# A change to a kernel

A Trainium2 kernel in Tile for eight cores. Each change is traced through the code before it is run; then its result is given, and at the end why.

## The inputs

From the reference program:

~~~python
kernel_name = 'mk_xattn_ffn_d1_seqx_r8_f7040b'
~~~

The reference program's inputs, by name, type and shape, before any split over the cores:

~~~text
x: bfloat16 [16, 128, 256]
ctx_2048: bfloat16 [16, 128, 256]
L0_xattn_Wq: bfloat16 [512, 256]
L0_xattn_Wk: bfloat16 [256, 64]
L0_xattn_Wv: bfloat16 [256, 64]
L0_xattn_Wsk: bfloat16 [256, 64]
L0_xattn_Wsv: bfloat16 [256, 64]
L0_xattn_Wo: bfloat16 [256, 256]
L0_ffn_w1: bfloat16 [1024, 256]
L0_ffn_w2: bfloat16 [256, 1024]
~~~

## The kernel

This version passes the check below.

~~~python
import ml_dtypes
import numpy as np
import concourse.bass as bass
import concourse.tile as tile
from concourse import mybir
ACT = mybir.ActivationFunctionType
ALU = mybir.AluOpType
ENG = mybir.EngineType
BF = mybir.dt.bfloat16
F16 = mybir.dt.float16
F32 = mybir.dt.float32
AX = mybir.AxisListType
EPS = 1e-5
MAGIC = 1536.0
NEG = -1.0e30
ALL = [list(range(8))]
def input_shard_spec():
    eight = ("core_a", "core_b", "hbm")
    return {
        "x": (eight, None, None),
        "ctx_2048": (eight, None, None),
        "L0_ffn_w1": (eight, None),
        "L0_ffn_w2": (None, eight),
    }
def _bias_table():
    kk = np.arange(32)[:, None]
    qq = np.arange(32)[None, :]
    def lane(delta, window):
        ok = (delta >= 0) & (delta < window)
        return delta, ok
    main = [lane(32 + qq - kk, 64), lane(32 + qq - kk, 32), lane(qq - kk, 64), lane(qq - kk, 32)]
    extra = [lane(qq - kk, 64), lane(qq - kk, 32), lane(64 + qq - kk, 64), lane(64 + qq - kk, 64)]
    out = np.zeros((128, 8, 3, 4, 32), np.float32)
    for h in range(32):
        slope = 2.0 ** (-8.0 * h / 32)
        for t, lanes in enumerate((main, main, extra)):
            for l, (delta, ok) in enumerate(lanes):
                r = 32 * ((l + (h // 4) % 2) % 4)
                out[r : r + 32, h // 4, t, h % 4] = np.where(ok, -slope * delta, NEG)
    return out.reshape(128, 3072).astype(ml_dtypes.bfloat16)
def kernel(tc, ins, outs):
    nc = tc.nc
    out = outs[0]
    x, ctxt = ins["x"], ins["ctx_2048"]
    bias_d = nc.inline_tensor(_bias_table(), name="bias_tab")
    ident_d = nc.inline_tensor(np.eye(128, dtype=np.float32).astype(ml_dtypes.bfloat16), name="ident_tab")
    gm = np.zeros((128, 4), np.float32)
    for p in range(128):
        gm[p, (p % 32) // 8] = 1.0 / np.sqrt(8.0)
    gmask_d = nc.inline_tensor(gm, name="gmask_tab")
    with (
        tc.sbuf_pool(name="const", bufs=1) as cp,
        tc.sbuf_pool(name="work", bufs=2) as wp,
        tc.sbuf_pool(name="pexp", bufs=4) as pp,
        tc.psum_pool(name="psum", bufs=1) as ps_pool,
    ):
        def bank(shape, dtype, name, b):
            return ps_pool.tile(shape, dtype, name=name, offset=2048 * b)
        xs = cp.tile([128, 2, 256], BF, name="xs")
        cs = cp.tile([128, 2, 256], BF, name="cs")
        wq = cp.tile([128, 4, 256], BF, name="wq")
        wk = cp.tile([128, 2, 2, 64], BF, name="wk")
        wv = cp.tile([128, 2, 2, 64], BF, name="wv")
        wo = cp.tile([128, 2, 256], BF, name="wo")
        woc = cp.tile([128, 2, 257], BF, name="woc")
        ws = cp.tile([128, 2, 256], BF, name="ws")
        bt = cp.tile([128, 8, 3, 128], BF, name="bt")
        idb = cp.tile([128, 128], BF, name="idb")
        idh = cp.tile([128, 128], F16, name="idh")
        gmask = cp.tile([128, 4], F32, name="gmask")
        mhalf = cp.tile([128, 4], F32, name="mhalf")
        ones = cp.tile([128, 128], F32, name="ones")
        warm = cp.tile([128, 512], BF, name="warm")
        dummy = cp.tile([128, 1], F32, name="dummy")
        wkx = cp.tile([128, 2, 2, 8, 4, 8], BF, name="wkx")
        vt = [cp.tile([128, 6, 8, 9], BF, name=f"vt{b}") for b in range(2)]
        atc = cp.tile([128, 2, 2, 128], BF, name="atc")
        atx = [cp.tile([128, 2, 128], BF, name=f"atx{b}") for b in range(2)]
        kt = [cp.tile([128, 2, 4, 2, 32], BF, name=f"kt{b}") for b in range(2)]
        kx = [cp.tile([128, 2, 3, 128], BF, name=f"kx{b}") for b in range(2)]
        qb = [cp.tile([128, 2, 4, 128], BF, name=f"qb{b}") for b in range(2)]
        pv = [bank([128, 4, 128], F32, f"pv{i}", 6 + i) for i in range(2)]
        ss = cp.tile([128, 2], F32, name="ss")
        rs = cp.tile([128, 8, 2], F32, name="rs")
        wt_mine = cp.tile([128, 4, 128], BF, name="wt_mine")
        wt = cp.tile([128, 8, 4, 128], BF, name="wt")
        mine = [cp.tile([128, 256], BF, name=f"mine{b}") for b in range(2)]
        ev = [cp.tile([128, 8, 256], BF, name=f"ev{b}") for b in range(2)]
        irms = cp.tile([128, 2], F32, name="irms")
        rms = cp.tile([128, 2], F32, name="rms")
        V, S, G, T = nc.vector, nc.scalar, nc.gpsimd, nc.tensor
        with (
            tc.manual_schedule(engines={ENG.PE, ENG.Activation, ENG.DVE, ENG.Pool, ENG.SP}),
            tc.collective(
                replica_groups=ALL, shared_outs=[rs[:], wt[:], ev[0][:], ev[1][:]], sems=4
            ) as cc,
        ):
            sem_ss, sem_wt, sem_0, sem_1 = cc.sems
            btv = bias_d[:, :].rearrange("p (h t c) -> p h t c", h=8, t=3)
            nc.sync.dma_start(out=xs[:], in_=x.rearrange("b t d -> t b d"))
            S.dma_start(out=cs[:], in_=ctxt.rearrange("b t d -> t b d"))
            nc.sync.dma_start(out=idb[:], in_=ident_d[:, :])
            S.dma_start(out=wk[:, 0], in_=ins["L0_xattn_Wsk"].rearrange("(k p) c -> p k c", p=128))
            nc.sync.dma_start(out=wk[:, 1], in_=ins["L0_xattn_Wk"].rearrange("(k p) c -> p k c", p=128))
            nc.sync.dma_start(out=wq[:], in_=ins["L0_xattn_Wq"].rearrange("(k p) c -> p k c", p=128))
            nc.sync.dma_start(out=gmask[:], in_=gmask_d[:, :])
            nc.sync.dma_start(out=bt[:, 0:2], in_=btv[:, 0:2])
            nc.sync.dma_start(out=ws[:, 0], in_=ins["L0_ffn_w1"][:, :])
            nc.sync.dma_start(
                out=ws[:, 1].rearrange("p (k f) -> p k f", k=2),
                in_=ins["L0_ffn_w2"].rearrange("(k p) f -> p k f", p=128),
            )
            nc.sync.dma_start(out=wv[:, 0], in_=ins["L0_xattn_Wsv"].rearrange("(k p) c -> p k c", p=128))
            nc.sync.dma_start(out=wv[:, 1], in_=ins["L0_xattn_Wv"].rearrange("(k p) c -> p k c", p=128))
            nc.sync.dma_start(out=bt[:, 2:8], in_=btv[:, 2:8])
            nc.sync.dma_start(out=wo[:], in_=ins["L0_xattn_Wo"].rearrange("(k p) c -> p k c", p=128))
            V.memset(warm[:].bitcast(F32), 0.0)
            V.memset(dummy[:], 0.0)
            for b in range(2):
                V.memset(pv[b][:], 0.0)
            S.activation(out=dummy[:], in_=dummy[:], func=ACT.Exp)
            G.memset(mhalf[:, 0:2], -0.5)
            G.memset(mhalf[:, 2:4], 0.5)
            G.memset(ones[:], 1.0)
            def init_v(b):
                G.memset(vt[b][:], 0.0)
                G.memset(vt[b][:, 0:3, :, 8:9], 1.0)
                for ty, lanes in ((3, (0, 1)), (4, (3,)), (5, (2,))):
                    for l in lanes:
                        G.memset(vt[b][32 * l : 32 * l + 32, ty, :, 8:9], 1.0)
            G.memset(kx[0][:], 0.0)
            init_v(0)
            def expand_k(s, eng):
                eng(
                    out=wkx[:, s].rearrange("p k h g d -> p (k h) g d"),
                    in_=wk[:, s].rearrange("p k (h d) -> p (k h) d", d=8).unsqueeze(2).broadcast_to([128, 16, 4, 8]),
                )
            expand_k(0, S.copy)
            def wake(n, bk):
                t = bank([128, 512], F32, f"wake{wake.n}", bk)
                wake.n += 1
                for _ in range(n):
                    T.matmul(t[:], warm[:, 0:128], warm[:], start=True, stop=True, skip_group_check=True)
            wake.n = 0
            wake(6, 2)
            mvs, ves, rstd, xn, xc = [], [], [], [], []
            for b in range(2):
                st = wp.tile([128, V.BN_STATS_DIM], F32, name=f"st{b}")
                mv = cp.tile([128, 3], F32, name=f"mv{b}")
                V.bn_stats(out=st[:], in_=xs[:, b])
                V.bn_aggr(out=mv[:, 0:2], in_=st[:])
                V.tensor_scalar(out=mv[:, 2:3], in0=mv[:, 1:2], scalar1=EPS, scalar2=None, op0=ALU.add)
                r = cp.tile([128, 1], F32, name=f"rstd{b}")
                G.tensor_tensor(out=r[:], in0=mv[:, 2:3], in1=mhalf[:, 0:1], op=ALU.pow)
                mvs.append(mv)
                rstd.append(r)
                xn.append(cp.tile([128, 256], BF, name=f"xn{b}"))
                xc.append(cp.tile([128, 256], F32, name=f"xc{b}"))
                if b == 0:
                    expand_k(1, G.tensor_copy)
            G.memset(kx[1][:], 0.0)
            init_v(1)
            tpc = bank([128, 4, 128], BF, "tpc", 4)
            for b in range(2):
                for c in range(2):
                    T.transpose(tpc[:, 2 * b + c], cs[:, b, c * 128 : c * 128 + 128], idb[:])
            S.copy(out=atc[:].rearrange("p b k t -> p (b k) t"), in_=tpc[:])
            wake(1, 2)
            def norm(b):
                V.tensor_scalar(
                    out=xn[b][:], in0=xs[:, b], scalar1=mvs[b][:, 0:1], scalar2=rstd[b][:, 0:1], op0=ALU.subtract, op1=ALU.mult
                )
                tp = bank([128, 2, 128], BF, f"tpx{b}", (5, 3)[b])
                for c in range(2):
                    T.transpose(tp[:, c], xn[b][:, c * 128 : c * 128 + 128], idb[:])
                V.tensor_copy(out=atx[b][:], in_=tp[:])
            def act(b, s, kc):
                return atc[:, b, kc] if s == 0 else atx[b][:, kc]
            kps, qps = {}, {}
            def proj_kq(b, ch):
                if b == 0 or ch == 0:
                    nch = 1 if b == 0 else 2
                    kt_ = bank([128, nch, 2, 128], F32, f"kp{b}{ch}", ((0, 4)[ch], 4)[b])
                    qt_ = bank([128, nch, 128], F32, f"qp{b}{ch}", ((1, 5)[ch], 5)[b])
                    for k in range(nch):
                        kps[b, ch + k] = kt_[:, k]
                        qps[b, ch + k] = qt_[:, k : k + 1]
                kp, qp = kps[b, ch], qps[b, ch]
                for s in range(2):
                    for kc in range(2):
                        T.matmul(
                            kp[:, s],
                            wkx[:, s, kc, 4 * ch : 4 * ch + 4].rearrange("p h g d -> p (h g d)"),
                            act(b, s, kc),
                            start=(kc == 0),
                            stop=(kc == 1),
                        )
                for kc in range(4):
                    T.matmul(
                        qp[:, 0], wq[:, kc, ch * 128 : ch * 128 + 128], act(b, kc // 2, kc % 2), start=(kc == 0), stop=(kc == 3)
                    )
            def evac_k(b, ch):
                S.copy(
                    out=kt[b][:, ch].rearrange("p c s k -> p s c k"),
                    in_=kps[b, ch].rearrange("p s (c k) -> p s c k", k=32),
                )
            def extra_k(b, chs):
                G.tensor_copy(out=kx[b][:, chs, 0, 0:64], in_=kt[b][:, chs, 0].rearrange("p h s k -> p h (s k)"))
                G.tensor_copy(out=kx[b][:, chs, 1, 96:128], in_=kt[b][:, chs, 0, 0])
                G.tensor_copy(out=kx[b][:, chs, 2, 64:96], in_=kt[b][:, chs, 1, 0])
            def evac_q(b, ch):
                V.tensor_tensor(
                    out=qb[b][:, ch],
                    in0=qps[b, ch].broadcast_to([128, 4, 128]),
                    in1=gmask[:].unsqueeze(2).broadcast_to([128, 4, 128]),
                    op=ALU.mult,
                )
            vps = {}
            def proj_v(b):
                vps[b] = vp = bank([128, 4, 64], F32, f"vp{b}", 5 - b)
                for i in range(4):
                    lanes = ((0, i), (1, i), (0, i + 1), (1, i + 1)) if i < 3 else ((0, 0), (1, 0), (0, 1), (0, 0))
                    for kc in range(2):
                        for l, (s, c) in enumerate(lanes):
                            T.matmul(
                                vp[32 * l : 32 * l + 32, i],
                                act(b, s, kc)[:, 32 * c : 32 * c + 32],
                                wv[:, s, kc],
                                start=(kc == 0),
                                stop=(kc == 1),
                                tile_position=(0, 32 * l),
                                skip_group_check=True,
                            )
            def evac_v(b):
                vp = vps[b]
                V.tensor_copy(out=vt[b][:, 0:3, :, 0:8], in_=vp[:, 0:3].rearrange("p i (h d) -> p i h d", d=8))
                for ty, l, n in ((3, 0, 2), (4, 3, 1), (5, 2, 1)):
                    r = slice(32 * l, 32 * l + 32 * n)
                    V.tensor_copy(out=vt[b][r, ty, :, 0:8], in_=vp[r, 3].rearrange("p (h d) -> p h d", d=8))
            pes = {}
            def scores(u):
                b, ch, jp = u // 4, (u // 2) % 2, u % 2
                ps = bank([128, 2, 512], F32, f"sc{u}", (2, 0)[u % 2])
                for jj in range(2):
                    hk = ch * 4 + jp * 2 + jj
                    for l in range(4):
                        k = 32 * ((l + jj) % 4)
                        src = bt[k : k + 32, hk]
                        T.matmul(
                            ps[32 * l : 32 * l + 32, jj],
                            idb[k : k + 32, k : k + 32],
                            bass.AP(src.tensor, src.offset, [src.ap[0], [128, 2], [128, 2], [1, 128]]),
                            start=True, stop=False, skip_group_check=True, tile_position=(k, 32 * l),
                        )
                for t in range(3):
                    for jj in range(2):
                        j = jp * 2 + jj
                        r = slice(32 * j, 32 * j + 32)
                        i = t + 1
                        T.matmul(
                            ps[:, jj, 128 * t : 128 * t + 128],
                            kt[b][r, ch, t : t + 2].rearrange("p c s k -> p (c s k)"),
                            qb[b][r, ch, :, 32 * i : 32 * i + 32],
                            start=False, stop=False, skip_group_check=True, tile_position=(32 * j, 0),
                        )
                for t, i in enumerate((0, 2, 3)):
                    for jj in range(2):
                        j = jp * 2 + jj
                        r = slice(32 * j, 32 * j + 32)
                        T.matmul(
                            ps[:, jj, 384:512],
                            kx[b][r, ch, t],
                            qb[b][r, ch, :, 32 * i : 32 * i + 32],
                            start=False, stop=(t == 2), skip_group_check=True, tile_position=(32 * j, 0),
                        )
                pe = pp.tile([128, 2, 4, 128], BF, name="pe")
                S.activation(
                    out=pe[:].rearrange("p a b c -> p (a b c)"), in_=ps[:].rearrange("p a b -> p (a b)"), func=ACT.Exp
                )
                pes[u] = pe
            def values(u0):
                b, ch = u0 // 4, (u0 // 2) % 2
                pvt = pv[ch]
                for t in range(6):
                    i = (1, 2, 3, 0, 2, 3)[t]
                    for j in range(4):
                        T.matmul(
                            pvt[32 * j : 32 * j + 9, i],
                            vt[b][:, t, ch * 4 + j],
                            pes[u0 + j // 2][:, j % 2, min(t, 3)],
                            start=(t == 0), stop=(t == 5), skip_group_check=True, tile_position=(0, 32 * j),
                        )
            ots = {}
            def finish_heads(b, ch):
                tq = wp.tile([128, 16, 32], F32, name="tq")
                V.transpose(out=tq[:].rearrange("p a b -> p (a b)"), in_=pv[ch][:].rearrange("p a b -> p (a b)"))
                rc = wp.tile([128, 16, 1], F32, name="rc")
                V.reciprocal(out=rc[:], in_=tq[:, :, 8:9])
                on = wp.tile([128, 16, 8], BF, name="on")
                V.tensor_tensor(out=on[:], in0=tq[:, :, 0:8], in1=rc[:].broadcast_to([128, 16, 8]), op=ALU.mult)
                ot = wp.tile([128, 128], BF, name=f"ot{ch}")
                V.transpose(out=ot[:], in_=on[:].rearrange("p a b -> p (a b)"))
                ots[b, ch] = ot
            def weights_sumsq():
                sq = wp.tile([128, 256], BF, name="sq")
                for w in range(2):
                    S.activation(out=sq[:], in_=ws[:, w], func=ACT.Square, accum_out=ss[:, w : w + 1])
                inc = cc.remote_dma_broadcast_einops(rs[:], ss[:], remote_sem=sem_ss, repeat="R p f -> S p R f")
                cc.wait_inc(sem_ss, inc, acquire=[rs[:]])
            ms = cp.tile([128, 2], F32, name="ms")
            def weights_scale():
                tot = wp.tile([128, 2], F32, name="tot")
                V.tensor_reduce(out=tot[:], in_=rs[:].rearrange("p r w -> p w r"), axis=AX.X, op=ALU.add)
                tp = bank([128, 2], F32, "wtot", 4)
                T.matmul(tp[:], ones[:], tot[:], start=True, stop=True)
                V.tensor_scalar(out=ms[:], in0=tp[:], scalar1=1.0 / (1024 * 256), scalar2=EPS, op0=ALU.mult, op1=ALU.max)
                G.tensor_tensor(out=rms[:], in0=ms[:], in1=mhalf[:, 0:2], op=ALU.pow)
            wf = cp.tile([128, 4, 128], F16, name="wf")
            def weights_quant():
                for w in range(2):
                    G.tensor_scalar(
                        out=wf[:, 2 * w : 2 * w + 2].rearrange("p a b -> p (a b)"), in0=ws[:, w],
                        scalar1=rms[:, w : w + 1], scalar2=MAGIC, op0=ALU.mult, op1=ALU.add,
                    )
                G.tensor_tensor(out=irms[:], in0=ms[:], in1=mhalf[:, 2:4], op=ALU.pow)
            def weights_share():
                tp = bank([128, 4, 128], F16, "wtr", 4)
                for c in range(4):
                    T.transpose(tp[:, c], wf[:, c], idh[:])
                wc = wp.tile([128, 4, 128], F16, name="wc")
                V.tensor_scalar(out=wc[:], in0=tp[:], scalar1=MAGIC + 1.0, scalar2=MAGIC - 1.0, op0=ALU.min, op1=ALU.max)
                V.tensor_scalar(out=wt_mine[:], in0=wc[:], scalar1=-MAGIC, scalar2=None, op0=ALU.add)
                inc = cc.remote_dma_broadcast_einops(
                    wt[:].rearrange("p r c f -> p r (c f)"), wt_mine[:].rearrange("p c f -> p (c f)"),
                    remote_sem=sem_wt, repeat="R p f -> S p R f",
                )
                cc.wait_inc(sem_wt, inc, acquire=[wt[:]])
            def center_wo():
                wsum = wp.tile([128, 2], F32, name="wsum")
                V.tensor_reduce(out=wsum[:], in_=wo[:], axis=AX.X, op=ALU.add)
                wneg = wp.tile([128, 2], F32, name="wneg")
                G.tensor_scalar(out=wneg[:], in0=wsum[:], scalar1=-1.0 / 256.0, scalar2=0.0, op0=ALU.mult, op1=ALU.add)
                for c in range(2):
                    G.tensor_scalar(
                        out=woc[:, c, 0:256], in0=wo[:, c], scalar1=wneg[:, c : c + 1], scalar2=1.0, op0=ALU.add, op1=ALU.mult
                    )
                    G.tensor_scalar(
                        out=woc[:, c, 256:257], in0=wneg[:, c : c + 1], scalar1=-1.0, scalar2=0.0, op0=ALU.mult, op1=ALU.add
                    )
            def center_x():
                for b in range(2):
                    nm = wp.tile([128, 1], F32, name="nm")
                    G.tensor_scalar(out=nm[:], in0=mvs[b][:, 0:1], scalar1=-1.0, scalar2=0.0, op0=ALU.mult, op1=ALU.add)
                    G.tensor_scalar(out=xc[b][:], in0=xs[:, b], scalar1=nm[:], scalar2=1.0, op0=ALU.add, op1=ALU.mult)
            st = [dict(), dict()]
            def ffn_a(b, bk):
                yp = bank([128, 257], F32, f"yp{b}", bk[0])
                for ch in range(2):
                    T.matmul(yp[:], ots[b, ch][:], woc[:, ch], start=(ch == 0), stop=(ch == 1))
                c = wp.tile([128, 256], F32, name="cx")
                sc = wp.tile([128, 4], F32, name="scal")
                V.tensor_tensor(out=c[:], in0=yp[:, 0:256], in1=xc[b][:], op=ALU.add)
                V.tensor_reduce(out=sc[:, 0:1], in_=c[:], axis=AX.X, op=ALU.max, apply_absolute_value=True)
                V.tensor_scalar(
                    out=sc[:, 1:2], in0=sc[:, 0:1], scalar1=float(EPS * np.sqrt(EPS)), scalar2=1.0 / 127.0, op0=ALU.max, op1=ALU.mult
                )
                V.reciprocal(out=sc[:, 2:3], in_=sc[:, 1:2])
                uq = wp.tile([128, 256], F16, name="uq")
                V.tensor_scalar(out=uq[:], in0=c[:], scalar1=sc[:, 2:3], scalar2=MAGIC, op0=ALU.mult, op1=ALU.add)
                tp = bank([128, 2, 128], F16, f"tpu{b}", bk[1])
                for k in range(2):
                    T.transpose(tp[:, k], uq[:, k * 128 : k * 128 + 128], idh[:])
                vs = wp.tile([128, 1], F32, name="vs")
                jk = wp.tile([128, 256], BF, name="jkv")
                S.activation(out=jk[:], in_=c[:], func=ACT.Square, accum_out=vs[:])
                m1 = wp.tile([128, 1], F32, name="m1")
                V.tensor_tensor(out=m1[:], in0=yp[:, 256:257], in1=mvs[b][:, 0:1], op=ALU.add)
                hs = wp.tile([128, 4], F32, name="hs")
                G.tensor_scalar(out=hs[:, 1:2], in0=vs[:], scalar1=1.0 / 256.0, scalar2=EPS, op0=ALU.mult, op1=ALU.add)
                G.tensor_tensor(out=hs[:, 2:3], in0=hs[:, 1:2], in1=mhalf[:, 0:1], op=ALU.pow)
                G.tensor_tensor(out=hs[:, 0:1], in0=sc[:, 1:2], in1=irms[:, 0:1], op=ALU.mult)
                G.tensor_tensor(out=hs[:, 3:4], in0=hs[:, 0:1], in1=hs[:, 2:3], op=ALU.mult)
                x1 = wp.tile([128, 256], F32, name="x1")
                G.tensor_scalar(out=x1[:], in0=c[:], scalar1=m1[:], scalar2=1.0, op0=ALU.add, op1=ALU.mult)
                st[b].update(x1=x1, hs=hs, tp=tp)
            def ffn_b(b, bk, eng):
                uqt = wp.tile([128, 2, 128], BF, name="uqt")
                if eng is V:
                    V.tensor_scalar(out=uqt[:], in0=st[b]["tp"][:], scalar1=-MAGIC, scalar2=None, op0=ALU.add)
                else:
                    S.activation(out=uqt[:], in_=st[b]["tp"][:], func=ACT.Copy, bias=-MAGIC)
                st[b]["hp"] = []
                for hf in range(2):
                    hp = bank([128, 512], F32, f"hp{b}{hf}", bk[hf])
                    for c in range(2):
                        T.matmul(hp[:], uqt[:, c], wt[:, 4 * hf : 4 * hf + 4, c], start=(c == 0), stop=(c == 1))
                    st[b]["hp"].append(hp)
            def gelu(b):
                hg = wp.tile([128, 1024], F32, name="hg")
                for hf in range(2):
                    S.activation(
                        out=hg[:, 512 * hf : 512 * hf + 512], in_=st[b]["hp"][hf][:], func=ACT.Gelu, scale=st[b]["hs"][:, 3:4]
                    )
                st[b]["hg"] = hg
            def absmax(b, fused):
                hg = st[b]["hg"]
                hm = wp.tile([128, 3], F32, name="hm")
                s2 = wp.tile([128, 3], F32, name="s2")
                if fused:
                    jk = wp.tile([128, 512], F32, name="jk")
                    V.tensor_tensor_reduce(
                        out=jk[:], in0=hg[:, 0:512], in1=hg[:, 512:1024], scale=1.0, scalar=EPS,
                        op0=ALU.abs_max, op1=ALU.max, accum_out=hm[:, 2:3],
                    )
                else:
                    for hf in range(2):
                        V.tensor_reduce(
                            out=hm[:, hf : hf + 1], in_=hg[:, 512 * hf : 512 * hf + 512], axis=AX.X, op=ALU.max,
                            apply_absolute_value=True,
                        )
                    V.tensor_scalar(out=hm[:, 2:3], in0=hm[:, 0:1], scalar1=hm[:, 1:2], scalar2=EPS, op0=ALU.max, op1=ALU.max)
                V.tensor_scalar(out=s2[:, 0:1], in0=hm[:, 2:3], scalar1=1.0 / 127.0, scalar2=None, op0=ALU.mult)
                V.reciprocal(out=s2[:, 1:2], in_=s2[:, 0:1])
                st[b]["s2"] = s2
            def requant(b, bk, parts):
                hg, s2 = st[b]["hg"], st[b]["s2"]
                hq = wp.tile([128, 1024], F16, name="hq")
                for eng, lo, hi in parts:
                    if eng is S:
                        S.activation(out=hq[:, lo:hi], in_=hg[:, lo:hi], func=ACT.Copy, scale=s2[:, 1:2], bias=MAGIC)
                    else:
                        eng.tensor_scalar(
                            out=hq[:, lo:hi], in0=hg[:, lo:hi], scalar1=s2[:, 1:2], scalar2=MAGIC, op0=ALU.mult, op1=ALU.add
                        )
                G.tensor_tensor(out=s2[:, 2:3], in0=s2[:, 0:1], in1=irms[:, 1:2], op=ALU.mult)
                tps = []
                for hf in range(2):
                    tp = bank([128, 4, 128], F16, f"tph{b}{hf}", bk[hf])
                    for f in range(4):
                        T.transpose(tp[:, f], hq[:, (4 * hf + f) * 128 : (4 * hf + f) * 128 + 128], idh[:])
                    tps.append(tp)
                st[b]["tps"] = tps
            def hq_evac(b, engs):
                st[b]["hqt"] = hqt = wp.tile([128, 8, 128], BF, name="hqt")
                for hf in range(2):
                    if engs[hf] is V:
                        V.tensor_scalar(
                            out=hqt[:, 4 * hf : 4 * hf + 4], in0=st[b]["tps"][hf][:], scalar1=-MAGIC, scalar2=None, op0=ALU.add
                        )
                    else:
                        S.activation(out=hqt[:, 4 * hf : 4 * hf + 4], in_=st[b]["tps"][hf][:], func=ACT.Copy, bias=-MAGIC)
            def ffn_c(b, bk):
                st[b]["fp"] = fp = bank([128, 256], F32, f"fp{b}", bk)
                for f in range(8):
                    T.matmul(fp[:], st[b]["hqt"][:, f], wt[:, f, 2:4], start=(f == 0), stop=(f == 7))
            def result(b):
                V.scalar_tensor_tensor(
                    out=mine[b][:], in0=st[b]["fp"][:], scalar=st[b]["s2"][:, 2:3], in1=st[b]["x1"][:], op0=ALU.mult, op1=ALU.add
                )
            ov = out.rearrange("(r b) t d -> b t r d", r=8)
            def send(b):
                sem = (sem_0, sem_1)[b]
                inc = cc.remote_dma_broadcast_einops(ev[b][:], mine[b][:], remote_sem=sem, repeat="R p f -> S p R f")
                cc.wait_inc(sem, inc, acquire=[ev[b][:]])
                nc.sync.dma_start(out=ov[b], in_=ev[b][:])
            norm(0)
            proj_kq(0, 0)
            norm(1)
            evac_k(0, 0)
            extra_k(0, slice(0, 1))
            evac_q(0, 0)
            proj_kq(0, 1)
            evac_k(0, 1)
            extra_k(0, slice(1, 2))
            evac_q(0, 1)
            weights_sumsq()
            scores(0)
            proj_kq(1, 0)
            proj_kq(1, 1)
            evac_k(1, 0)
            evac_k(1, 1)
            extra_k(1, slice(0, 2))
            scores(1)
            evac_q(1, 0)
            evac_q(1, 1)
            G.tensor_copy(out=idh[:], in_=idb[:])
            proj_v(0)
            proj_v(1)
            evac_v(0)
            scores(2)
            values(0)
            evac_v(1)
            scores(3)
            weights_scale()
            weights_quant()
            finish_heads(0, 0)
            scores(4)
            center_wo()
            weights_share()
            values(2)
            center_x()
            scores(5)
            finish_heads(0, 1)
            scores(6)
            values(4)
            ffn_a(0, (4, 5))
            finish_heads(1, 0)
            scores(7)
            ffn_b(0, (4, 5), V)
            values(6)
            gelu(0)
            finish_heads(1, 1)
            wake(2, 0)
            ffn_a(1, (0, 1))
            wake(1, 2)
            ffn_b(1, (2, 3), S)
            absmax(0, False)
            requant(0, (4, 5), ((G, 0, 512), (G, 512, 1024)))
            gelu(1)
            hq_evac(0, (S, S))
            wake(1, 2)
            ffn_c(0, 6)
            absmax(1, False)
            requant(1, (0, 1), ((V, 0, 512), (S, 512, 1024)))
            result(0)
            send(0)
            hq_evac(1, (V, S))
            ffn_c(1, 7)
            result(1)
            send(1)
~~~

## The check

Each version is built for the chip and then run in the instruction-level simulator with its race detector on. The run must end, and the outputs must be finite and agree with the reference within bounds. A version can fail by a data race, a semaphore race, a deadlock, NaN or inf, wrong values, a read of memory that it has not written, or a refusal by the build. The simulator fills memory that was never written with NaN and refuses most reads of bytes that still belong to an earlier tile. Tile gives a tile its slot at its first write; tiles of one tag take their slots in the order in which the code first writes them, while other ready work may be reordered; a deadlock over slots is found when the kernel is built.

## Change 1, to the kernel above

~~~diff
--- before.py
+++ after.py
@@ -79,7 +79,7 @@
         kt = [cp.tile([128, 2, 4, 2, 32], BF, name=f"kt{b}") for b in range(2)]
         kx = [cp.tile([128, 2, 3, 128], BF, name=f"kx{b}") for b in range(2)]
         qb = [cp.tile([128, 2, 4, 128], BF, name=f"qb{b}") for b in range(2)]
-        pv = [bank([128, 4, 128], F32, f"pv{i}", 6 + i) for i in range(2)]
+        pv = [bank([128, 4, 128], F32, "pv0", 6), None]
         ss = cp.tile([128, 2], F32, name="ss")
         rs = cp.tile([128, 8, 2], F32, name="rs")
         wt_mine = cp.tile([128, 4, 128], BF, name="wt_mine")
@@ -116,8 +116,7 @@
             nc.sync.dma_start(out=wo[:], in_=ins["L0_xattn_Wo"].rearrange("(k p) c -> p k c", p=128))
             V.memset(warm[:].bitcast(F32), 0.0)
             V.memset(dummy[:], 0.0)
-            for b in range(2):
-                V.memset(pv[b][:], 0.0)
+            V.memset(pv[0][:], 0.0)
             S.activation(out=dummy[:], in_=dummy[:], func=ACT.Exp)
             G.memset(mhalf[:, 0:2], -0.5)
             G.memset(mhalf[:, 2:4], 0.5)
@@ -180,8 +179,8 @@
             def proj_kq(b, ch):
                 if b == 0 or ch == 0:
                     nch = 1 if b == 0 else 2
-                    kt_ = bank([128, nch, 2, 128], F32, f"kp{b}{ch}", ((0, 4)[ch], 4)[b])
-                    qt_ = bank([128, nch, 128], F32, f"qp{b}{ch}", ((1, 5)[ch], 5)[b])
+                    kt_ = bank([128, nch, 2, 128], F32, f"kp{b}{ch}", ((0, 4)[ch], 7)[b])
+                    qt_ = bank([128, nch, 128], F32, f"qp{b}{ch}", ((1, 5)[ch], 4)[b])
                     for k in range(nch):
                         kps[b, ch + k] = kt_[:, k]
                         qps[b, ch + k] = qt_[:, k : k + 1]
@@ -324,7 +323,7 @@
                     )
                 G.tensor_tensor(out=irms[:], in0=ms[:], in1=mhalf[:, 2:4], op=ALU.pow)
             def weights_share():
-                tp = bank([128, 4, 128], F16, "wtr", 4)
+                tp = bank([128, 4, 128], F16, "wtr", 5)
                 for c in range(4):
                     T.transpose(tp[:, c], wf[:, c], idh[:])
                 wc = wp.tile([128, 4, 128], F16, name="wc")
@@ -474,56 +473,55 @@
             extra_k(0, slice(1, 2))
             evac_q(0, 1)
             weights_sumsq()
+            G.tensor_copy(out=idh[:], in_=idb[:])
             scores(0)
+            scores(1)
+            weights_scale()
+            proj_v(0)
+            evac_v(0)
+            weights_quant()
+            scores(2)
             proj_kq(1, 0)
             proj_kq(1, 1)
             evac_k(1, 0)
             evac_k(1, 1)
             extra_k(1, slice(0, 2))
-            scores(1)
             evac_q(1, 0)
             evac_q(1, 1)
-            G.tensor_copy(out=idh[:], in_=idb[:])
-            proj_v(0)
+            pv[1] = bank([128, 4, 128], F32, "pv1", 7)
+            scores(3)
+            weights_share()
+            center_wo()
+            center_x()
+            scores(4)
+            values(0)
             proj_v(1)
-            evac_v(0)
-            scores(2)
-            values(0)
             evac_v(1)
-            scores(3)
-            weights_scale()
-            weights_quant()
             finish_heads(0, 0)
-            scores(4)
-            center_wo()
-            weights_share()
+            scores(5)
             values(2)
-            center_x()
-            scores(5)
             finish_heads(0, 1)
             scores(6)
+            ffn_a(0, (4, 5))
             values(4)
-            ffn_a(0, (4, 5))
-            finish_heads(1, 0)
             scores(7)
             ffn_b(0, (4, 5), V)
+            finish_heads(1, 0)
             values(6)
             gelu(0)
             finish_heads(1, 1)
-            wake(2, 0)
+            wake(4, 0)
+            absmax(0, False)
             ffn_a(1, (0, 1))
-            wake(1, 2)
+            requant(0, (4, 5), ((G, 0, 512), (G, 512, 1024)))
             ffn_b(1, (2, 3), S)
-            absmax(0, False)
-            requant(0, (4, 5), ((G, 0, 512), (G, 512, 1024)))
+            hq_evac(0, (S, S))
             gelu(1)
-            hq_evac(0, (S, S))
-            wake(1, 2)
             ffn_c(0, 6)
             absmax(1, False)
-            requant(1, (0, 1), ((V, 0, 512), (S, 512, 1024)))
             result(0)
             send(0)
+            requant(1, (0, 1), ((V, 0, 512), (S, 512, 1024)))
             hq_evac(1, (V, S))
             ffn_c(1, 7)
             result(1)
~~~

### Trace

1. The hunks, in order.
 - `pv` becomes `[bank([128, 4, 128], F32, "pv0", 6), None]`, so pv1 has no tile at the start.
 - The loop `V.memset(pv[b][:], 0.0)` becomes `V.memset(pv[0][:], 0.0)`.
 - In `proj_kq`, for b=1, `kt_` moves from bank 4 to bank 7 and `qt_` from bank 5 to bank 4.
 - The "wtr" tile moves from bank 4 to bank 5.
 - The call list is reordered. `idh`, `scores(1)`, `weights_scale`, `proj_v(0)` and `scores(3)`, `scores(4)` come earlier; `values(0)` and `proj_v(1)` come later. `pv[1] = bank([128, 4, 128], F32, "pv1", 7)` is created after `evac_q(1, 1)`.
 - In the tail, `wake(2, 0)` becomes `wake(4, 0)`, both `wake(1, 2)` calls go, and `absmax(0)`, `requant(0)`, `hq_evac(0)` and `send(0)` come earlier.

2. The name `pv[1]`. `values` reads `pvt = pv[ch]` and `finish_heads` reads `pv[ch]` at call time. The first use with ch=1 is `values(2)`, since u0=2 gives (2//2)%2 = 1. It follows the assignment, so no `None` is indexed.

3. Bank 7 in time. Does kp10 collide with pv1? `kt_` for b=1 has shape [128, 2, 2, 128] F32: 512 words, 2048 bytes, the whole bank. `proj_kq(1, 0)` and `proj_kq(1, 1)` write all of it, and `S.copy` in `evac_k(1, 0)` and `evac_k(1, 1)` reads it. pv1's first write is in `values(2)`, well after those copies in program order, and Tile orders overlapping tiles by their accesses. No race and no circular wait here.

4. Bank 4 in time: tpc (read by the `atc` copy), kp01 (read by `evac_k(0,1)`), wtot (read by the `ms` scaling), qp10 (read by both `evac_q(1, ...)`), vp1 (read by `evac_v(1)`), yp0, hp00, then tph00. Each reader stands before the next writer in the call list. In particular `weights_scale()` precedes `proj_kq(1, 0)`, and `evac_q(1, 1)` precedes `proj_v(1)`.

5. Bank 5 in time: tpx0, qp01 (read by `evac_q(0, 1)`), vp0 (read by `evac_v(0)`), wtr (read by the `wc` clamp), tpu0, hp01, tph01. `evac_v(0)` precedes `weights_share()`, so the move to bank 5 is in order.

6. The "pe" tag has four slots (`pexp`, bufs=4). Does `scores(4)` before `values(0)` deadlock? Exps 0, 1, 2 and 3 fill the four slots. Exp 4 on ScalarE waits for pe0, whose last reader is `values(0)` on TensorE. TensorE's order is the scores(4) matmuls, then values(0). The scores(4) matmuls need bank 2 free of sc2, which exp 2 gives. `values(0)` needs pes[0], pes[1], vt[0] and pv0, none of them from exp 4. So TensorE passes, pe0 is released and exp 4 runs. Exp 5 takes pe1's slot, freed by the same values. Exp 6 and exp 7 need pe2 and pe3, read by `values(2)`, which stands before `scores(6)`. No cycle.

7. The weights path. `G.tensor_copy(out=idh...)` now precedes everything that uses idh. `weights_scale` makes VectorE wait for rs; the senders of rs need `ss` from the ScalarE squares, issued before. `weights_quant` precedes `weights_share`. `irms` is written in `weights_quant`, and `xc` in `center_x`, both before `ffn_a(0)`. These close.

8. Does the later `values(0)` still read written data? vt[0] is filled by `evac_v(0)` and `init_v(0)`. `values(4)` needs vt[1], filled by `evac_v(1)` before `scores(5)`, and writes pv0 after `finish_heads(0, 0)` has read it. `finish_heads(1, 0)` now follows `ffn_b(0)`, before `ffn_c(0, 6)` reuses bank 6. Good.

9. Tail. `requant(0, (4, 5))` reuses hp00 and hp01 after `gelu(0)`, placed earlier. `ffn_a(1, (0, 1))` follows `wake(4, 0)` and exp 7 on bank 0/1. `requant(1, (0, 1))` follows `ffn_b(1)`, which reads tpu1 in bank 1. Work tiles named hs, x1, s2, hg and hq appear once per b, two slots each. `send(0)` waits on sem_0, which no one else increments. Nothing found.

10. The removed memset: who writes all of pv1 before it is read? `values` writes `pvt[32 * j : 32 * j + 9, i]` for j = 0..3 and i in (1, 2, 3, 0, 2, 3): partitions 0-8, 32-40, 64-72 and 96-104, all four i. Partitions 9-31, 41-63, 73-95 and 105-127 get nothing from it. `finish_heads(0, 1)` then does `V.transpose(out=tq..., in_=pv[ch][:]...)`, reading all 128 partitions by 512 columns. For pv0 the memset still covers the gap. For pv1 no such line is left.

11. Would the gap hold finite values? Physically yes: kp10 wrote every word of bank 7 in step 3, so the bytes are old key projections rather than NaN. On the chip they would be harmless: the 32x32 block transpose sends partitions 9-31 to columns 9-31 of `tq`, and only `tq[:, :, 0:8]` and `tq[:, :, 8:9]` are used later. So neither wrong values nor NaN in an output follows.

12. But the read itself is of bytes last written under tile kp10, through the tile pv1. The check states that most reads of bytes still belonging to an earlier tile are refused. The matmuls do not cover these rows: the Trainium skill's PSUM page says that a matmul sets has_written over the whole quadrant, yet leaves the data of the inactive partitions untouched. So the 23 rows per quadrant remain kp10's at `finish_heads(0, 1)`.

13. Weighing. Banks, slots, semaphores and ordering close. The one certain fault, on any schedule, is the full-bank transpose of pv1 with 92 of its 128 partitions never written for that tile. It is met at `finish_heads(0, 1)`, on the first pass over bank 7. The forecast is a refused stale read.

Verdict before the run: it reads memory that it has not written, or goes out of bounds (chance of passing: 13 in 100).

### Result

The version read memory that it had not written, or went out of bounds.

~~~text
concourse.bass_interp.WorkerFailure: Worker process crashed during simulation: 1 (exit code 1), 2 (exit code 1), 3 (exit code 1), 4 (exit code 1), 5 (exit code 1), 6 (exit code 1), 7 (exit code 1), 8 (exit code 1)
Worker 1 raised RuntimeError: Attempt to read data for psum tensor pv1_408 (id: 18) accessed memory that's potentially conflicting with
- kp10_383 (line 58, id: 16)
(The other workers' errors are in this exception's `raised`, and on stderr.)
~~~

## Trying a fix

Steps 10 and 12 found it: the message's pv1_408 (id 18) is the tile `finish_heads(0, 1)` transposes whole, and kp10_383 (id 16) still owns its 92 unwritten partitions in bank 7. The lost `V.memset` of pv1 must return, after that tile is created.

~~~diff
--- before.py
+++ after.py
@@ -490,4 +490,5 @@
             evac_q(1, 1)
             pv[1] = bank([128, 4, 128], F32, "pv1", 7)
+            V.memset(pv[1][:], 0.0)
             scores(3)
             weights_share()
~~~

The memset writes all 128 partitions and 512 columns of pv1 before `values(2)`, so the transpose reads only pv1's bytes. It adds a VectorE wait for both `evac_k(1, ...)` copies of kp10; these need only the earlier projections, so no cycle is seen. The main risk is a fault in the reordered tail that the first error hid; its banks and tags appear to close, so a pass is likely. Chance of passing: 88 in 100.

The patched version passed the check.

The pass confirms that zeroing all of pv1 before `values(2)` removes the refused read; the patched version was not run on a chip. The patch cures the fault and restores one line that the change dropped. It adds a VectorE write that waits for kp10's readers. "must return" is too strong: another write through pv1 that covers the missing rows before the transpose and leaves the sums of `values(2)` intact would do. "these need only the earlier projections" is false: ScalarE's queue also puts those copies behind `scores(2)`'s Exp.

## Why change 1 failed

The deciding rule is the check's own: most reads of bytes that still belong to an earlier tile are refused, and this VectorE transpose's read was. In the passing kernel `V.memset(pv[b][:], 0.0)` covered both tiles, and no other tile used bank 7 until fp1, after pv1's last read.

By the code, only the checker objects: the stale rows land in columns 9-31 of `tq`, and only columns 0-8 are used.

The trace in hindsight. The forecast was right, and steps 10 and 12 decided it. Step 9 is false where it says "`send(0)` waits on sem_0, which no one else increments": all eight cores push into each receiver's sem_0 through `remote_sem=sem`, and `cc.wait_inc` only declares the gain; the later read of `ev[0]` by the output DMA waits. The first stop says nothing about the later steps on the tail; the patched version's pass covers the same call order in the simulator.

To carry over. When a change drops a tile's memset, or lets another tile use its bytes first, compare the bytes that the tile's own writes cover, partitions and columns alike, with those its readers take.
